# A change to a kernel

A Trainium2 kernel in raw Bass. Each change is traced through the code before it is run; then its result is given, and at the end why.

## The inputs

The reference program's inputs, by name, type and shape:

~~~text
L0_attn_x: float32 [8, 512, 128]
L0_attn_Wq: float32 [128, 128]
L0_attn_Wk: float32 [128, 128]
L0_attn_Wv: float32 [128, 128]
L0_ffn_Wqkv: float32 [6, 128, 3072]
L0_ffn_q_scale: float32 [6, 64]
L0_ffn_k_scale: float32 [6, 64]
L0_ffn_Wo: float32 [6, 1024, 128]
L0_ffn_ln_g: float32 [6, 128]
L0_ffn_ln_b: float32 [6, 128]
L0_ffn_W1: float32 [6, 128, 682]
L0_ffn_b1: float32 [6, 682]
L0_ffn_W2: float32 [6, 341, 128]
L0_ffn_b2: float32 [6, 128]
~~~

## The kernel

This version passes the check below. Parts that the changes do not touch are left out, as marked.

~~~python
from contextlib import ExitStack
import numpy as np
import concourse.bass as bass
from concourse import mybir
F32 = mybir.dt.float32
BF16 = mybir.dt.bfloat16
I32 = mybir.dt.int32
ALU = mybir.AluOpType
ACT = mybir.ActivationFunctionType
AX = mybir.AxisListType
P = 128
B, N, C = 8, 512, 128
# ... lines 13 to 20 left out
class Signal:
    def __init__(self, sem, per):
        self.sem, self.per = sem, per
    def at(self, batch, n):
        assert 1 <= n <= self.per
        return batch * self.per + self.per + n
    def before(self, batch):
        return batch * self.per + self.per
def rsqrt(eng, y, x, t, steps, batch, n):
    eng.tensor_scalar(y.bitcast(I32), x.bitcast(I32), -0.5, RSQRT_MAGIC, ALU.mult, ALU.add).then_inc(steps.sem, 1)
    for i in range(3):
        eng.wait_ge(steps.sem, steps.at(batch, n + 3 * i + 1))
        eng.tensor_tensor(t, y, y, ALU.mult).then_inc(steps.sem, 1)
        eng.wait_ge(steps.sem, steps.at(batch, n + 3 * i + 2))
        eng.scalar_tensor_tensor(t, t, -0.5, x, ALU.mult, ALU.mult).then_inc(steps.sem, 1)
        eng.wait_ge(steps.sem, steps.at(batch, n + 3 * i + 3))
        eng.scalar_tensor_tensor(y, t, 1.5, y, ALU.add, ALU.mult).then_inc(steps.sem, 1)
    eng.wait_ge(steps.sem, steps.at(batch, n + RSQRT_LINKS))
RSQRT_LINKS = 10
NORM_LINKS = RSQRT_LINKS + 2
def layernorm_part(nc, x_dram, ident_dram, X):
    with ExitStack() as ctx:
        sb = lambda n, s, d=F32: ctx.enter_context(nc.sbuf_tensor(n, s, d))
        sem = lambda n: ctx.enter_context(nc.semaphore(n))
        xt = sb("ln_xt", [P, B * T, C])
        xn = sb("ln_xn", [P, B * T, C])
        ident = sb("ln_ident", [P, P])
        stats = sb("ln_stats", [P, B * T, 6])
        mv = sb("ln_mv", [P, B * T, 2])
        var = sb("ln_var", [P, B * T])
        rstd = sb("ln_rstd", [P, B * T])
        tmp = sb("ln_tmp", [P, B * T])
        tr = ctx.enter_context(nc.psum_tensor("ln_tr", [P, 2, 512], F32))
        loaded, ident_loaded, normed, transposed, copied = (
            sem(n) for n in ("ln_loaded", "ln_ident_loaded", "ln_normed", "ln_transposed", "ln_copied"))
        chain = Signal(sem("ln_chain"), 3 + RSQRT_LINKS)
# ... lines 57 to 62 left out
        def _(dve):
            dve.sem_inc(chain.sem, chain.per)
            dve.wait_ge(loaded, 16)
            for i in range(B * T):
                last = dve.bn_stats(stats[:, i, :], xt[:, i, :])
            last.then_inc(chain.sem, 1)
            dve.wait_ge(chain.sem, chain.at(0, 1))
            for i in range(B * T):
                last = dve.bn_aggr(mv[:, i, :], stats[:, i, :])
            last.then_inc(chain.sem, 1)
# ... lines 73 to 75 left out
            rsqrt(dve, rstd[:], var[:], tmp[:], chain, 0, 3)
            for i in range(B * T):
                dve.tensor_scalar(xn[:, i, :], xt[:, i, :], mv[:, i, 0:1], rstd[:, i:i + 1],
                                  ALU.subtract, ALU.mult).then_inc(normed, 1)
        @block.tensor
        def _(pe):
            pe.wait_ge(ident_loaded, 16)
            for b in range(B):
# ... lines 84 to 86 left out
                for t in range(T):
                    last = pe.transpose(tr[:, b % 2, t * P:(t + 1) * P], xn[:, b * T + t, :], ident[:])
                last.then_inc(transposed, 1)
        @block.scalar
        def _(act):
            for b in range(B):
                act.wait_ge(transposed, b + 1)
                act.copy(X[:, b, 1:1 + N], tr[:, b % 2, :]).then_inc(copied, 1)
        @block.gpsimd
        def _(pool):
            pool.memset(X[:, :, 0:1], 0.0)
def global_attention_part(nc, x_dram, w_dram, rope_dram, ident_dram, X, sum_dram, parts_dram, maxes_dram):
    with ExitStack() as ctx:
        sb = lambda n, s, d=F32: ctx.enter_context(nc.sbuf_tensor(n, s, d))
        ps = lambda n, s, d=F32: ctx.enter_context(nc.psum_tensor(n, s, d))
        sem = lambda n: ctx.enter_context(nc.semaphore(n))
# ... lines 103 to 149 left out
        def place(h):
            return 64 * (h % 2), h // 2
        @block.sync
        def _(sp):
# ... lines 154 to 159 left out
            with sp.Fori(0, B) as b:
                sp.wait_ge(y_ready.sem, y_ready.before(b))
                sp.dma_start(xraw[:], x_dram[bass.ds(b, 1)].rearrange("o (t p) c -> p (o t) c", p=P)).then_inc(x_loaded.sem, 16)
                for a in range(2):
                    sp.wait_ge(parts_ready.sem, parts_ready.at(b, 3 * a + 3))
                    sp.dma_start(parts_dram[bass.ds(b, 1), :, a].rearrange("o p c n -> (o p) c n"), parts[:, a]).then_inc(parts_out[a].sem, 16)
                sp.wait_ge(st_ready.sem, st_ready.before(b))
                for a, dst in ((0, qs), (1, ks)):
                    sp.wait_ge(parts_out[a].sem, parts_out[a].at(b, 16))
                    for z in range(2):
                        for j, term in enumerate(TERMS):
                            at = 64 * z + GD * j
                            src = parts_dram[bass.ds(b, 1), :, a, term[a]].rearrange("o (hp z d) n -> z d (o hp) n", z=2, d=GD)
                            sp.dma_start(dst[at:at + GD], src[z]).then_inc(stacked.sem, 16)
                sp.wait_ge(m_steps.sem, m_steps.at(b, 6))
                sp.dma_start(maxes_dram[bass.ds(b, 1)].rearrange("o r c n -> (o r) c n"), mparts[:]).then_inc(m_out.sem, 16)
                sp.wait_ge(m_out.sem, m_out.at(b, 16))
                for z in range(2):
                    src = maxes_dram[bass.ds(b, 1)].rearrange("o (hp z t) c n -> z c (o hp) t n", z=2, t=T)[z]
# ... lines 179 to 181 left out
                sp.dma_start(sum_dram[bass.ds(b, 1)].rearrange("o (t p) c -> p (o t) c", p=P), y[:]).then_inc(stored.sem, 16)
            sp.wait_ge(stored.sem, stored.before(B))
        @block.tensor
        def _(pe):
# ... lines 186 to 188 left out
            with pe.Fori(0, B) as b:
# ... lines 190 to 196 left out
                for t in range(T):
                    last = pe.matmul(aux_ps[:, 0, t * P:(t + 1) * P], xa[:, t * P:(t + 1) * P], w[:, 4, :], start=True, stop=True)
                last.then_inc(proj_ready.sem, 1)
                pe.wait_ge(stacked.sem, stacked.at(b, stacked.per))
                for i in range(GH * T):
                    z, hp = place(i // T)
# ... lines 203 to 212 left out
                def pv(q):
# ... lines 214 to 217 left out
                    for c in range(4):
                        last = pe.matmul(pv_ps[32 * c:32 * c + 32, j % 2, :], va[:, kt, 4 * j + c, :],
                                         pt[:, (2 * q + c // 2) % 8, c % 2, :], start=(kt == 0), stop=(kt == T - 1),
                                         skip_group_check=True)
                    last.then_inc(pv_done.sem, 1)
                def out(j):
# ... lines 224 to 230 left out
                    for t in range(T):
                        last = pe.transpose(aux_ps[:, j % 2, t * P:(t + 1) * P], os[:, j % 2, t * P:(t + 1) * P], ident[:])
                    last.then_inc(ot_ready.sem, 1)
                pe.wait_ge(m_rows.sem, m_rows.at(b, m_rows.per))
                pe.wait_ge(v_ready.sem, v_ready.at(b, 1))
                for q in range(16):
                    j, kt = q // T, q % T
                    for c in range(4):
                        z, hp = place(4 * j + c)
# ... lines 240 to 253 left out
        def _(dve):
# ... lines 255 to 261 left out
            with dve.Fori(0, B) as b:
# ... lines 263 to 267 left out
                for i in range(GH * T):
                    dve.wait_ge(s_ready.sem, s_ready.at(b, i + 1))
                    dve.tensor_reduce(mx[:, i:i + 1], s_ps[:, i % 4, :], AX.X, ALU.max).then_inc(max_done.sem, 1)
# ... lines 271 to 291 left out
        def _(act):
# ... lines 293 to 295 left out
            with act.Fori(0, B) as b:
# ... lines 297 to 321 left out
        def _(pool):
            for s in (xa_ready, full_ready, y_ready):
                pool.sem_inc(s.sem, s.per)
            with pool.Fori(0, B) as b:
                pool.wait_ge(proj_ready.sem, proj_ready.before(b))
                pool.tensor_copy(xa[:], X[:, bass.ds(b, 1), 1:1 + N].rearrange("p o n -> p (o n)")).then_inc(xa_ready.sem, 1)
# ... lines 328 to 338 left out
LAYERS = 6
LH, LD = 16, 64
HALF = LD // 2
INNER = LH * LD
WIN = 32
NW = N // WIN
SPAN = 2 * WIN
HID = C * 4 * 2 // 3
CHUNKS = tuple((k, min(P, HID - k)) for k in range(0, HID, P))
NC_ = len(CHUNKS)
# ... lines 349 to 352 left out
def layers_part(nc, X, d):
    with ExitStack() as ctx:
        sb = lambda n, s, dt=F32: ctx.enter_context(nc.sbuf_tensor(n, s, dt))
        ps = lambda n, s, dt=F32: ctx.enter_context(nc.psum_tensor(n, s, dt))
        sem = lambda n: ctx.enter_context(nc.semaphore("ly_" + n))
# ... lines 358 to 385 left out
        kbd = sb("ly_kbd", [P, 2, 4, WIN + N])
# ... lines 387 to 395 left out
        rstd = sb("ly_rstd", [P, 3, T])
# ... lines 397 to 436 left out
        x1_done = signal("x1_done", 1)
        xf_done = signal("xf_done", 2)
        mean_ready = signal("mean_ready", 1)
        xc_done = signal("xc_done", 1)
        csq_done = signal("csq_done", 1)
        var_ready = signal("var_ready", 1)
        var_steps = signal("var_steps", 1 + RSQRT_LINKS)
        rb_ready = signal("rb_ready", 1)
        xg_done = signal("xg_done", 1)
        xn_done = signal("xn_done", 1)
        h_ready = signal("h_ready", 2 * NC_)
        gate_done = signal("gate_done", NC_)
        hid_done = signal("hid_done", NC_)
# ... lines 450 to 468 stand in the diff
        @block.sync
        def _(sp):
            for s in (core_loaded, raw_loaded, tail_loaded, kbd_loaded):
                sp.sem_inc(s.sem, s.per)
            one = lambda a, layer: a[bass.ds(layer, 1)] if not isinstance(layer, int) else a[layer:layer + 1]
            def load_core(layer):
                sp.dma_start(wqk[:], one(d["wqk"], layer).rearrange("o p u i c -> p (o u) i c")).then_inc(core_loaded.sem, 16)
                sp.dma_start(gains[:], one(d["gains"], layer).rearrange("o p c -> p (o c)")).then_inc(core_loaded.sem, 16)
            def load_raw(layer):
                sp.dma_start(wv_raw[:], one(d["wv"], layer).rearrange("o p h c -> p (o h) c")).then_inc(raw_loaded.sem, 16)
                sp.dma_start(wo_raw[:], one(d["wo"], layer).rearrange("o p h c -> p (o h) c")).then_inc(raw_loaded.sem, 16)
            def load_tail(layer):
                sp.dma_start(w1[:], one(d["w1"], layer).rearrange("o p c -> p (o c)")).then_inc(tail_loaded.sem, 16)
                sp.dma_start(w2[:], one(d["w2"], layer).rearrange("o p h c -> p (o h) c")).then_inc(tail_loaded.sem, 16)
                sp.dma_start(vec[:], one(d["vec"], layer).rearrange("o p c -> p (o c)")).then_inc(tail_loaded.sem, 16)
# ... lines 484 to 490 left out
            def new_layer(layer):
                if isinstance(layer, int) and layer == 0:
                    return
# ... lines 494 to 503 stand in the diff
                for g in range(UNITS):
                    sp.wait_ge(kn_done.sem, kn_done.at(n, 2 * g + 2))
                    for half in range(2):
                        for h in range(4):
                            sp.dma_start(kbd[32 * h:32 * h + 32, half, h, WIN:], kn[32 * h:32 * h + 32, half, :]).then_inc(kbd_loaded.sem, 16)
            layers(sp, body, new_layer, old_layer)
        @block.tensor
        def _(pe):
            for s in (mvo_ready, proj_ready, ns_ready, ss_ready, r_ready, s_ready, t_ready, xtr_ready, u_ready,
                      att_ready, mean_ready, var_ready, rb_ready, h_ready, ffn_ready):
                pe.sem_inc(s.sem, s.per)
# ... lines 515 to 523 stand in the diff
                    for i in tiles:
                        k = 4 * g + i - 2
                        if k < 0:
# ... lines 527 to 532 left out
                def square_sums(g):
                    if g == 0:
                        pe.wait_ge(kn_done.sem, kn_done.before(n))
                    else:
                        pe.wait_ge(kn_done.sem, kn_done.at(n, 2 * g))
                    pe.wait_ge(sq_done.sem, sq_done.at(n, 4 * g + 4))
                    for i in range(4):
                        last = pe.matmul(nr_ps[32 * i:32 * i + 32, :], heads[:], sq[:, i, :], start=True, stop=True)
                    last.then_inc(ns_ready.sem, 1)
                def sums_by_token(g):
                    pe.wait_ge(ns_copied.sem, ns_copied.at(n, g + 1))
                    for t in range(T):
                        last = pe.matmul(nr_ps[:, 8 * t:8 * t + 8], nsum[:, t * P:(t + 1) * P], pick[:], start=True, stop=True)
                    last.then_inc(ss_ready.sem, 1)
                def spread_norms(g):
                    pe.wait_ge(rn_steps.sem, rn_steps.at(n, (g + 1) * NORM_LINKS))
                    for t in range(T):
                        last = pe.transpose(nr_ps[:, t * P:(t + 1) * P],
                                            rnx[:, t].rearrange("p h d -> p (h d)"), ident[:])
                    last.then_inc(r_ready.sem, 1)
                def scores(g):
# ... lines 554 to 565 left out
                    for w in range(NW):
                        t, c = w // 4, w % 4
                        for half in range(2):
                            last = pe.matmul(st_ps[32 * c:32 * c + 32, t // 2, 256 * (t % 2):256 * (t % 2) + 256],
                                             qr[:, g % 2, half, WIN * w:WIN * w + WIN], kbd[:, half, :, WIN * w:WIN * w + SPAN],
                                             start=False, stop=(half == 1), skip_group_check=True)
                    last.then_inc(s_ready.sem, 1)
                def token_transposes(r):
                    if r == 0:
                        pe.wait_ge(s_scaled.sem, s_scaled.at(n, 2))
                    else:
                        pe.wait_ge(xtok_done.sem, xtok_done.at(n, 1))
                    for i in range(8):
                        w = 8 * r + i
                        for z in range(2):
                            last = pe.matmul(st_ps[64 * z:64 * z + SPAN, i // 4, (i % 4) * P:(i % 4 + 1) * P],
                                             xs[:, WIN * w:WIN * w + SPAN], ident[:], start=True, stop=True)
                    last.then_inc(xtr_ready.sem, 1)
                def prob_transposes(g, n=n):
# ... lines 585 to 592 left out
                    for hp in range(2):
                        for t in range(T):
                            last = pe.transpose(st_ps[:, hp, t * P:(t + 1) * P], sx[:, g % 2, t, 2 * hp:2 * hp + 2, :], ident[:])
                    last.then_inc(t_ready.sem, 1)
                def attend(*ks):
                    for k in ks:
                        if k == 0:
                            pe.wait_ge(pt_done.sem, pt_done.at(m, 4))
                            pe.wait_ge(xtok_done.sem, xtok_done.at(m, 2))
                            pe.wait_ge(hid_done.sem, hid_done.before(m))
                            pe.wait_ge(gate_done.sem, gate_done.before(m))
# ... lines 604 to 611 left out
                def combine(r, half):
                    if half == 0:
                        pe.wait_ge(u_copied.sem, u_copied.at(m, 4 * r + 4))
                        if r == 0:
                            pe.wait_ge(x2_done.sem, x2_done.before(m))
                    for h in range(8 * half, 8 * half + 8):
                        last = pe.matmul(to_ps[:, P * r:P * r + P], mvo[:, h, :], u[:, h, r % 2], start=(h == 0), stop=(h == LH - 1),
                                         skip_group_check=True)
                    if half:
                        last.then_inc(att_ready.sem, 1)
                def value_output():
                    pe.wait_ge(raw_loaded.sem, raw_loaded.at(fresh, raw_loaded.per))
                    pe.wait_ge(u_copied.sem, u_copied.before(n))
                    for j in range(2):
                        if j:
                            pe.wait_ge(mvo_copied.sem, mvo_copied.at(fresh, 2))
# ... lines 628 to 633 left out
                                    mm.then_inc(mvo_ready.sem, 1)
                    pe.wait_ge(mvo_copied.sem, mvo_copied.at(fresh, 4))
                def mean():
# ... lines 637 to 648 stand in the diff
                def hidden(c):
# ... lines 650 to 712 stand in the diff
            for s in (prod_done, rn_steps, kn_done, s_scaled, s_max, p_sum,
                      x1_done, xc_done, var_steps, xg_done, hid_done, x2_done, rot_ready):
                dve.sem_inc(s.sem, s.per)
# ... lines 716 to 719 left out
            def new_layer(layer):
                dve.wait_ge(core_loaded.sem, core_loaded.at(layer, core_loaded.per))
                for i in range(8):
# ... lines 723 to 731 stand in the diff
                        for table, k in unit_tables(i):
                            if g == 0:
                                dve.wait_ge(rot_done.sem, rot_done.before(n))
                            elif i % 2 == 0:
                                dve.wait_ge(rot_done.sem, rot_done.at(n, 4 * (g - 1) + i + 2))
                            dve.tensor_tensor(prod[:, k, :], pj_ps[:, i % 2, :], rot[:, table, :], ALU.mult).then_inc(prod_done.sem, 1)
                def norms(g):
                    dve.wait_ge(ss_ready.sem, ss_ready.at(n, g + 1))
                    if g >= 2:
                        dve.wait_ge(r_ready.sem, r_ready.at(n, g - 1))
                    done = g * NORM_LINKS
                    dve.tensor_scalar(ss[:], nr_ps[:, 0:8 * T].rearrange("p (t k) -> p t k", k=8), TINY, None, ALU.max).then_inc(rn_steps.sem, 1)
                    dve.wait_ge(rn_steps.sem, rn_steps.at(n, done + 1))
                    rsqrt(dve, rn[:, g % 2], ss[:], rt[:], rn_steps, n, done + 1)
                    dve.tensor_copy(rnx[:], rn[:, g % 2, :, 4:8].unsqueeze(3).to_broadcast([P, T, 4, HALF])).then_inc(rn_steps.sem, 1)
                def scale_keys(g):
                    dve.wait_ge(r_ready.sem, r_ready.at(n, g + 1))
                    if g == 0:
                        dve.wait_ge(kbd_loaded.sem, kbd_loaded.before(n))
                    else:
                        dve.wait_ge(kbd_loaded.sem, kbd_loaded.at(n, 16 * 8 * g))
# ... lines 753 to 759 stand in the diff
                    else:
                        dve.wait_ge(t_ready.sem, t_ready.before(n))
                    dve.tensor_tensor(sx[:, g % 2], st_ps[:].rearrange("p b (t h k) -> p (b t) h k", h=4, k=SPAN),
# ... lines 763 to 768 left out
                    dve.tensor_reduce(smax[:, g % 2], sx[:, g % 2], AX.X, ALU.max).then_inc(s_max.sem, 1)
                def prob_sums(g, n=n):
                    dve.wait_ge(p_exp.sem, p_exp.at(n, g + 1))
                    if g >= 2:
                        dve.wait_ge(p_ready.sem, p_ready.at(n, g - 1))
                    else:
                        dve.wait_ge(p_ready.sem, p_ready.before(n))
# ... lines 776 to 829 stand in the diff
            for s in (xs_ready, xf_done, sq_done, ns_copied, p_exp, pt_done, xtok_done, u_copied, csq_done, xn_done, mvo_copied, gate_done):
# ... lines 831 to 844 stand in the diff
                    act.wait_ge(x1_done.sem, x1_done.at(m, 1))
                    act.wait_ge(xc_done.sem, xc_done.before(m))
                    for dst, src in shifts(xf[:], tail_place):
                        act.copy(dst, src.rearrange("p o n -> p (o n)")).then_inc(xf_done.sem, 1)
                def squares(g, *tiles):
                    for i in tiles:
                        act.wait_ge(proj_ready.sem, proj_ready.at(n, 4 * g + i + 1))
                        if i == 0:
                            if g == 0:
                                act.wait_ge(ns_ready.sem, ns_ready.before(n))
                            else:
                                act.wait_ge(ns_ready.sem, ns_ready.at(n, g))
                        act.activation(sq[:, i, :], pj_ps[:, i % 2, :], ACT.Square).then_inc(sq_done.sem, 1)
                def copy_sums(g):
                    act.wait_ge(ns_ready.sem, ns_ready.at(n, g + 1))
                    if g == 0:
                        act.wait_ge(ss_ready.sem, ss_ready.before(n))
                    else:
                        act.wait_ge(ss_ready.sem, ss_ready.at(n, g))
                    act.copy(nsum[:], nr_ps[:]).then_inc(ns_copied.sem, 1)
                def exponentials(g, n=n):
                    act.wait_ge(s_less.sem, s_less.at(n, g + 1))
                    act.activation(sx[:, g % 2], sx[:, g % 2], ACT.Exp).then_inc(p_exp.sem, 1)
                def copy_probs(g, n=n):
                    act.wait_ge(t_ready.sem, t_ready.at(n, g + 1))
                    if g == 0:
                        act.wait_ge(u_ready.sem, u_ready.before(n))
                    act.copy(pt[:, :, 2 * g:2 * g + 2, :].rearrange("p w h q -> p h w q"),
                             st_ps[:].rearrange("p h (w q) -> p h w q", q=WIN)).then_inc(pt_done.sem, 1)
                def copy_tokens(r):
                    act.wait_ge(xtr_ready.sem, xtr_ready.at(n, r + 1))
                    if r == 0:
                        act.wait_ge(u_ready.sem, u_ready.before(n))
                    act.copy(xtok[:, 8 * r:8 * r + 8, :].rearrange("p w c -> p (w c)"), st_ps[:].rearrange("p b x -> p (b x)")).then_inc(xtok_done.sem, 1)
                def take_u(*ks):
                    for k in ks:
                        if k % 2 == 0:
                            if k < 4:
                                act.wait_ge(att_ready.sem, att_ready.before(m))
                            else:
                                act.wait_ge(att_ready.sem, att_ready.at(m, k // 2 - 1))
                        for z in range(2):
                            act.wait_ge(u_ready.sem, u_ready.at(m, 2 * k + z + 1))
                            act.copy(u[:].rearrange("p (h z) r w q -> p z r w h q", z=2)[:, z, k // 2 % 2, 2 * (k % 2):2 * (k % 2) + 2],
                                     ta_ps[:, z, :].rearrange("p (w h q) -> p w h q", w=2, q=WIN)).then_inc(u_copied.sem, 1)
                def copy_mvo():
                    for j in range(2):
                        for z in range(2):
                            act.wait_ge(mvo_ready.sem, mvo_ready.at(fresh, 2 * j + z + 1))
                            act.copy(mvo[:].rearrange("p (j h z) c -> p j z h c", j=2, z=2)[:, j, z],
# ... lines 895 to 944 stand in the diff
                        if i < 2:
                            if g < 2:
                                pool.wait_ge(s_ready.sem, s_ready.before(n))
# ... lines 948 to 950 left out
                        else:
                            if g == 0:
                                pool.wait_ge(kn_done.sem, kn_done.before(n))
                            else:
                                pool.wait_ge(kn_done.sem, kn_done.at(n, 2 * g))
# ... lines 956 to 962 stand in the diff
                def normal_probs(g, n=n):
# ... lines 964 to 974 stand in the diff
        sb = lambda n, s: ctx.enter_context(nc.sbuf_tensor(n, s, F32))
        sem = lambda n: ctx.enter_context(nc.semaphore(n))
        part = sb("fi_part", [P, B * T, C])
        res = sb("fi_res", [P, B * T, C])
        ident = sb("fi_ident", [P, P])
        xt = sb("fi_xt", [P, 2, N])
        tr = ctx.enter_context(nc.psum_tensor("fi_tr", [P, 2, 512], F32))
# ... lines 982 to 985 left out
        def _(sp):
            sp.dma_start(part[:], rows(sum_dram)).then_inc(loaded, 16)
            sp.dma_start(ident[:], ident_dram).then_inc(loaded, 16)
            for b in range(B):
                sp.wait_ge(added, b + 1)
                sp.dma_start(rows(out_dram)[:, b * T:(b + 1) * T], res[:, b * T:(b + 1) * T]).then_inc(stored, 16)
            sp.wait_ge(stored, 16 * B)
        @block.scalar
        def _(act):
            for b in range(B):
                if b >= 2:
                    act.wait_ge(transposed, b - 1)
                act.copy(xt[:, b % 2, :], X[:, b, 1:1 + N]).then_inc(copied, 1)
        @block.tensor
        def _(pe):
            pe.wait_ge(loaded, 32)
            for b in range(B):
# ... lines 1003 to 1005 left out
                for t in range(T):
                    last = pe.transpose(tr[:, b % 2, t * P:(t + 1) * P], xt[:, b % 2, t * P:(t + 1) * P], ident[:])
                last.then_inc(transposed, 1)
        @block.vector
        def _(dve):
            dve.wait_ge(loaded, 32)
            for b in range(B):
# ... lines 1013 to 1015 left out
def program(nc, a):
    with nc.sbuf_tensor("x_all", [P, B, 1 + N], F32) as X:
        layernorm_part(nc, a["x"], a["ident"], X)
        global_attention_part(nc, a["x"], a["ga_w"], a["ga_rope"], a["ident"], X, a["sum"], a["ga_parts"], a["ga_maxes"])
        layers_part(nc, X, a)
        final_part(nc, a["sum"], a["ident"], X, a["out"])
# ... lines 1022 to 1036 left out
def score_mask():
# ... lines 1038 to 1040 left out
    first = (np.arange(P)[:, None] >= WIN) | (k[None] >= WIN)
    m = np.zeros((P, T, 4, SPAN), np.float32)
    m[:] = np.where(seen, 0, MASKED)[:, None, None]
    m[:, 0] = np.where(seen & first, 0, MASKED)[:, None]
# ... lines 1045 to 1060 left out
def laid_out(i):
# ... lines 1062 to 1064 left out
    qkv = a["L0_ffn_Wqkv"].reshape(LAYERS, C, 3, LH, LD)
    qk = qkv[:, :, :2].reshape(LAYERS, C, 2, UNITS, 4, 2, HALF).transpose(0, 1, 3, 2, 5, 4, 6)
    pair = lambda m: m.reshape(LAYERS, LH // 2, P, C).transpose(0, 2, 1, 3)
    w2 = np.zeros((LAYERS, NC_, P, C), np.float32)
    vec = np.zeros((LAYERS, P, NVEC), np.float32)
# ... lines 1070 to 1073 left out
    gains = np.stack([np.tile(a["L0_ffn_" + name].reshape(LAYERS, 2, HALF)[:, half], (1, 4))
                      for name in ("q_scale", "k_scale") for half in range(2)], axis=2)
    vec[:, :, V_G], vec[:, :, V_BLN], vec[:, :, V_B2] = a["L0_ffn_ln_g"], a["L0_ffn_ln_b"], a["L0_ffn_b2"]
    return {
        "x": a["L0_attn_x"],
        "ga_w": np.stack([wq, wq[:, swap], wk, wk[:, swap], wv], axis=1),
        "wqk": qk.reshape(LAYERS, C, UNITS, 4, P),
        "wv": pair(qkv[:, :, 2].reshape(LAYERS, C, INNER).transpose(0, 2, 1)),
# ... lines 1082 to 1087 left out
def kernel(**inputs):
# ... lines 1089 to 1097 left out
    for n, shape, dt, kind in (("sum", (B, N, C), F32, "Internal"), ("ga_parts", (B, P, 2, 3, N), BF16, "Internal"),
                               ("ga_maxes", (B, GH * T, 3, P), BF16, "Internal"), ("out", (B, N, C), F32, "ExternalOutput")):
# ... lines 1100 to 1103 left out
~~~

## The check

Each version is built for the chip and then run in the instruction-level simulator with its race detector on. The run must end, and the outputs must be finite and agree with the reference within bounds. A version can fail by a data race, a semaphore race, a deadlock, NaN or inf, wrong values, a read of memory that it has not written, or a refusal by the build. The simulator fills memory that was never written with NaN and refuses most reads of bytes that still belong to an earlier tile.

## Change 1, to the kernel above

~~~diff
--- before.py
+++ after.py
@@ -450,19 +450,26 @@
         ffn_ready = signal("ffn_ready", 1)
         x2_done = signal("x2_done", 1)
         block = ctx.enter_context(nc.Block())
-        def layers(eng, body, new_layer=lambda layer: None, old_layer=lambda layer, n: None):
+        def layers(eng, body, new_layer=lambda layer: None, old_layer=lambda layer: None):
+            last = LAYERS - 1
+            def middle(layer):
+                with eng.Fori(2, B) as b:
+                    n = layer * B + b
+                    body((n, b), (n - 1, b - 1), (n - 2, b - 2, layer), None)
             new_layer(0)
-            body((0, 0), None, 0)
-            with eng.Fori(0, LAYERS - 1) as layer:
-                with eng.Fori(1, B) as b:
-                    body((layer * B + b, b), (layer * B + b - 1, b - 1, layer), None)
+            body((0, 0), None, None, 0)
+            body((1, 1), (0, 0), None, None)
+            with eng.Fori(0, last) as layer:
+                middle(layer)
+                n = layer * B + B
                 new_layer(layer + 1)
-                body((layer * B + B, 0), (layer * B + B - 1, B - 1, layer), layer + 1)
-                old_layer(layer, layer * B + B)
-            first = (LAYERS - 1) * B
-            with eng.Fori(1, B) as b:
-                body((b + first, b), (b + first - 1, b - 1, LAYERS - 1), None)
-            body(None, (first + B - 1, B - 1, LAYERS - 1), None)
+                body((n, 0), (n - 1, B - 1), (n - 2, B - 2, layer), layer + 1)
+                body((n + 1, 1), (n, 0), (n - 1, B - 1, layer), None)
+                old_layer(layer)
+            middle(last)
+            n = LAYERS * B
+            body(None, (n - 1, B - 1), (n - 2, B - 2, last), None)
+            body(None, None, (n - 1, B - 1, last), None)
         def unit_tables(i):
             k, upper = i // 2, i % 2
             return ((4 * k + 1, 4 * k + 1), (4 * k + 2, 4 * k + 2)) if upper else ((4 * k, 4 * k), (4 * k + 3, 4 * k + 3))
@@ -494,10 +501,10 @@
                 sp.wait_ge(proj_ready.sem, proj_ready.at(layer * B - 1, proj_ready.per))
                 load_core(layer)
                 load_raw(layer)
-            def old_layer(layer, n):
-                sp.wait_ge(x2_done.sem, x2_done.before(n))
+            def old_layer(layer):
+                sp.wait_ge(x2_done.sem, x2_done.before(layer * B + B))
                 load_tail(layer + 1)
-            def body(core, tail, fresh):
+            def body(core, tail, ffn, fresh):
                 if core is None:
                     return
                 n, _ = core
@@ -515,9 +522,10 @@
             pe.wait_ge(consts, 16 * 7)
             def new_layer(layer):
                 pe.wait_ge(core_loaded.sem, core_loaded.at(layer, core_loaded.per))
-            def body(core, tail, fresh):
+            def body(core, tail, ffn, fresh):
                 n, place = core or (None, None)
-                m, tail_place, layer = tail or (None, None, None)
+                m, tail_place = tail or (None, None)
+                q, ffn_place, layer = ffn or (None, None, None)
                 def project(g, *tiles):
                     if g == 0:
                         pe.wait_ge(xs_ready.sem, xs_ready.at(n, 2))
@@ -637,12 +645,12 @@
                     pe.wait_ge(xf_done.sem, xf_done.at(m, 2))
                     pe.matmul(ta_ps[:, 0, :], ones[:], xf[:], start=True, stop=True).then_inc(mean_ready.sem, 1)
                 def variance():
-                    pe.wait_ge(csq_done.sem, csq_done.at(m, 1))
+                    pe.wait_ge(csq_done.sem, csq_done.at(q, 1))
                     for t in range(T):
                         last = pe.matmul(ta_ps[:, 1, t:t + 1], csq[:, t * P:(t + 1) * P], ones[:, 0:1], start=True, stop=True)
                     last.then_inc(var_ready.sem, 1)
                 def spread_rstd():
-                    pe.wait_ge(var_steps.sem, var_steps.at(m, 1 + RSQRT_LINKS))
+                    pe.wait_ge(var_steps.sem, var_steps.at(q, 1 + RSQRT_LINKS))
                     for t in range(T):
                         last = pe.transpose(ta_ps[:, 0, t * P:(t + 1) * P], rstd[:, 1, t:t + 1].to_broadcast([P, P]), ident[:])
                     last.then_inc(rb_ready.sem, 1)
@@ -650,63 +658,66 @@
                     k, w = CHUNKS[c]
                     if c == 0:
                         pe.wait_ge(tail_loaded.sem, tail_loaded.at(layer, tail_loaded.per))
-                        pe.wait_ge(xn_done.sem, xn_done.at(m, 1))
+                        pe.wait_ge(xn_done.sem, xn_done.at(q, 1))
                     for side in (1, 0):
                         if c:
                             used = gate_done if side else hid_done
-                            pe.wait_ge(used.sem, used.at(m, c))
+                            pe.wait_ge(used.sem, used.at(q, c))
                         pe.matmul(ta_ps[0:w, side, :], w1[:, side * HID + k:side * HID + k + w], csq[:],
                                   start=True, stop=True).then_inc(h_ready.sem, 1)
                 def down(c):
                     k, w = CHUNKS[c]
-                    pe.wait_ge(hid_done.sem, hid_done.at(m, c + 1))
+                    pe.wait_ge(hid_done.sem, hid_done.at(q, c + 1))
                     if c == 0:
-                        pe.wait_ge(x1_done.sem, x1_done.at(m, 1))
+                        pe.wait_ge(x1_done.sem, x1_done.at(q, 1))
                     last = pe.matmul(to_ps[:], w2[0:w, c, :], hid[0:w, c, :], start=(c == 0), stop=(c == NC_ - 1), skip_group_check=True)
                     if c == NC_ - 1:
                         last.then_inc(ffn_ready.sem, 1)
-                C_, T_ = core is not None, tail is not None
+                C_, T_, F_ = core is not None, tail is not None, ffn is not None
                 if C_: project(0, 0, 1)
+                if F_: variance()
+                if C_: project(0, 2, 3)
+                if F_: spread_rstd()
                 if T_: prob_transposes(2, m)
-                if C_: project(0, 2, 3); square_sums(0); sums_by_token(0)
-                if T_: prob_transposes(3, m); attend(0, 1)
-                if C_: spread_norms(0)
-                if T_: attend(2)
-                if C_: project(1, 0)
-                if T_: attend(3)
-                if C_: project(1, 1)
-                if T_: combine(0, 0); combine(0, 1)
-                if C_: project(1, 2)
+                if C_: square_sums(0)
+                if F_: hidden(0)
+                if C_: sums_by_token(0); project(1, 0)
+                if F_: hidden(1)
+                if C_: project(1, 1); spread_norms(0); project(1, 2)
+                if T_: prob_transposes(3, m)
+                if F_: hidden(2)
+                if C_: project(1, 3)
+                if F_: down(0); down(1); down(2)
+                if T_: attend(0)
+                if C_: square_sums(1)
+                if T_: attend(1)
+                if C_: sums_by_token(1)
+                if T_: attend(2, 3)
+                if C_: scores(0); spread_norms(1); project(2, 0)
+                if T_: combine(0, 0)
+                if C_: project(2, 1)
+                if T_: combine(0, 1)
+                if C_: project(2, 2)
+                if T_: attend(4)
+                if C_: project(2, 3)
+                if T_: attend(5)
+                if C_: square_sums(2)
                 if T_: combine(1, 0)
-                if C_: project(1, 3)
-                if T_: combine(1, 1)
-                if C_: square_sums(1)
-                if T_: attend(4)
-                if C_: scores(0); sums_by_token(1)
-                if T_: attend(5); combine(2, 0)
-                if C_: spread_norms(1); project(2, 0)
+                if C_: sums_by_token(2)
+                if T_: combine(1, 1); attend(6)
+                if C_: scores(1); spread_norms(2); project(3, 0)
+                if T_: attend(7)
+                if C_: project(3, 1); token_transposes(0); project(3, 2)
+                if T_: combine(2, 0)
+                if C_: project(3, 3); token_transposes(1); square_sums(3)
                 if T_: combine(2, 1)
-                if C_: project(2, 1)
-                if T_: attend(6)
-                if C_: project(2, 2)
-                if T_: attend(7)
-                if C_: project(2, 3); square_sums(2); scores(1); sums_by_token(2)
+                if C_: sums_by_token(3); prob_transposes(0)
                 if T_: combine(3, 0)
-                if C_: token_transposes(0); spread_norms(2)
+                if C_: scores(2); spread_norms(3)
                 if T_: combine(3, 1)
                 if fresh is not None: value_output()
-                if C_: token_transposes(1); prob_transposes(0); project(3, 0, 1)
+                if C_: prob_transposes(1); scores(3)
                 if T_: mean()
-                if C_: project(3, 2, 3); square_sums(3)
-                if T_: variance()
-                if C_: scores(2); sums_by_token(3)
-                if T_: spread_rstd()
-                if C_: spread_norms(3)
-                if T_: hidden(0)
-                if C_: prob_transposes(1)
-                if T_: hidden(1)
-                if C_: scores(3)
-                if T_: hidden(2); down(0); down(1); down(2)
             layers(pe, body, new_layer)
         @block.vector
         def _(dve):
@@ -723,9 +734,10 @@
                     table, gain = 2 * (i // 4) + i % 2, 2 * (i // 4) + (0, 1, 1, 0)[i % 4]
                     dve.tensor_scalar(rot[:, i, :], tables[:, table, :], gains[:, gain:gain + 1], None, ALU.mult).then_inc(rot_ready.sem, 1)
                 dve.wait_ge(rot_ready.sem, rot_ready.at(layer, 8))
-            def body(core, tail, fresh):
+            def body(core, tail, ffn, fresh):
                 n, place = core or (None, None)
-                m, tail_place, layer = tail or (None, None, None)
+                m, tail_place = tail or (None, None)
+                q, ffn_place, layer = ffn or (None, None, None)
                 def products(g, *tiles):
                     for i in tiles:
                         dve.wait_ge(sq_done.sem, sq_done.at(n, 4 * g + i + 1))
@@ -753,7 +765,7 @@
                     dve.wait_ge(rot_done.sem, rot_done.at(n, 4 * g + 4))
                     for half in range(2):
                         dve.tensor_tensor(kn[:, half, :], kr[:, half, :], nr_ps[:], ALU.mult).then_inc(kn_done.sem, 1)
-                def scale_scores(g):
+                def scale_scores(g, n=n):
                     dve.wait_ge(s_ready.sem, s_ready.at(n, g + 1))
                     if g >= 2:
                         dve.wait_ge(t_ready.sem, t_ready.at(n, g - 1))
@@ -776,54 +788,57 @@
                     dve.tensor_reduce(rsum[:, g % 2], sx[:, g % 2], AX.X, ALU.add).then_inc(p_sum.sem, 1)
                     dve.wait_ge(p_sum.sem, p_sum.at(n, 2 * g + 1))
                     dve.reciprocal(rsum[:, g % 2], rsum[:, g % 2]).then_inc(p_sum.sem, 1)
-                xb = None if tail is None else X[:, bass.ds(tail_place, 1), 1:1 + N].rearrange("p o n -> p (o n)")
+                batch = lambda place: X[:, bass.ds(place, 1), 1:1 + N].rearrange("p o n -> p (o n)")
                 def attention_sum():
                     dve.wait_ge(att_ready.sem, att_ready.at(m, 4))
+                    xb = batch(tail_place)
                     dve.tensor_tensor(xb, to_ps[:], xb, ALU.add).then_inc(x1_done.sem, 1)
                 def centre():
                     dve.wait_ge(mean_ready.sem, mean_ready.at(m, 1))
                     dve.tensor_tensor(xc[:], xf[:], ta_ps[:, 0, :], ALU.subtract).then_inc(xc_done.sem, 1)
                 def deviation():
-                    dve.wait_ge(var_ready.sem, var_ready.at(m, 1))
+                    dve.wait_ge(var_ready.sem, var_ready.at(q, 1))
                     dve.tensor_scalar(rstd[:, 0, :], ta_ps[:, 1, 0:T], EPS, None, ALU.add).then_inc(var_steps.sem, 1)
-                    dve.wait_ge(var_steps.sem, var_steps.at(m, 1))
-                    rsqrt(dve, rstd[:, 1, :], rstd[:, 0, :], rstd[:, 2, :], var_steps, m, 1)
+                    dve.wait_ge(var_steps.sem, var_steps.at(q, 1))
+                    rsqrt(dve, rstd[:, 1, :], rstd[:, 0, :], rstd[:, 2, :], var_steps, q, 1)
                 def normalise():
-                    dve.wait_ge(rb_ready.sem, rb_ready.at(m, 1))
+                    dve.wait_ge(rb_ready.sem, rb_ready.at(q, 1))
                     dve.wait_ge(tail_loaded.sem, tail_loaded.at(layer, tail_loaded.per))
                     dve.scalar_tensor_tensor(csq[:], xc[:], vec[:, V_G:V_G + 1], ta_ps[:, 0, :], ALU.mult, ALU.mult).then_inc(xg_done.sem, 1)
                 def gated(c):
                     k, w = CHUNKS[c]
-                    dve.wait_ge(h_ready.sem, h_ready.at(m, 2 * c + 2))
-                    dve.wait_ge(gate_done.sem, gate_done.at(m, c + 1))
+                    dve.wait_ge(h_ready.sem, h_ready.at(q, 2 * c + 2))
+                    dve.wait_ge(gate_done.sem, gate_done.at(q, c + 1))
                     if c == 0:
-                        dve.wait_ge(ffn_ready.sem, ffn_ready.before(m))
+                        dve.wait_ge(ffn_ready.sem, ffn_ready.before(q))
                     dve.scalar_tensor_tensor(hid[0:w, c, :], ta_ps[0:w, 0, :], vec[0:w, V_B1 + c:V_B1 + c + 1], gate[0:w, c % 2, :],
                                              ALU.add, ALU.mult).then_inc(hid_done.sem, 1)
                 def ffn_sum():
-                    dve.wait_ge(ffn_ready.sem, ffn_ready.at(m, 1))
-                    dve.wait_ge(xf_done.sem, xf_done.at(m, 2))
+                    dve.wait_ge(ffn_ready.sem, ffn_ready.at(q, 1))
+                    dve.wait_ge(xf_done.sem, xf_done.at(q, 2))
+                    xb = batch(ffn_place)
                     dve.scalar_tensor_tensor(xb, to_ps[:], vec[:, V_B2:V_B2 + 1], xb, ALU.add, ALU.add).then_inc(x2_done.sem, 1)
-                C_, T_ = core is not None, tail is not None
-                if C_: products(0, 0, 1, 2)
+                C_, T_, F_ = core is not None, tail is not None, ffn is not None
+                if T_: scale_scores(3, m)
+                if C_: products(0, 0, 1)
+                if F_: deviation()
+                if C_: products(0, 2)
+                if F_: normalise()
+                if C_: products(0, 3); norms(0)
+                if F_: gated(0)
                 if T_: prob_sums(3, m)
-                if C_: products(0, 3); norms(0); scale_keys(0); products(1, 0, 1, 2, 3)
-                if C_: norms(1); scale_scores(0); scale_keys(1)
-                if C_: products(2, 0, 1); prob_sums(0); products(2, 2, 3)
-                if C_: norms(2); scale_scores(1); scale_keys(2)
+                if C_: products(1, 0, 1); scale_keys(0)
+                if F_: gated(1)
+                if C_: products(1, 2)
+                if F_: gated(2)
+                if C_: products(1, 3)
+                if F_: ffn_sum()
+                if C_: norms(1); scale_keys(1); scale_scores(0); products(2, 0, 1); prob_sums(0); products(2, 2, 3)
+                if C_: norms(2); scale_keys(2); scale_scores(1); products(3, 0, 1, 2); prob_sums(1); products(3, 3); norms(3)
                 if T_: attention_sum()
-                if C_: products(3, 0, 1)
+                if C_: scale_keys(3); scale_scores(2)
                 if T_: centre()
-                if C_: products(3, 2, 3); prob_sums(1)
-                if T_: deviation()
-                if C_: norms(3)
-                if T_: normalise()
-                if C_: scale_scores(2); scale_keys(3)
-                if T_: gated(0); gated(1)
-                if C_: scale_scores(3)
-                if T_: gated(2)
                 if C_: prob_sums(2)
-                if T_: ffn_sum()
             layers(dve, body, new_layer)
         @block.scalar
         def _(act):
@@ -831,14 +846,15 @@
                 act.sem_inc(s.sem, s.per)
             act.wait_ge(init, 2)
             shifts = lambda dst, b: ((dst[0:64], X[0:64, bass.ds(b, 1), 1:1 + N]), (dst[64:128], X[64:128, bass.ds(b, 1), 0:N]))
-            def body(core, tail, fresh):
+            def body(core, tail, ffn, fresh):
                 n, place = core or (None, None)
-                m, tail_place, layer = tail or (None, None, None)
+                m, tail_place = tail or (None, None)
+                q, ffn_place, layer = ffn or (None, None, None)
                 def tokens():
                     act.wait_ge(proj_ready.sem, proj_ready.before(n))
                     act.wait_ge(xtr_ready.sem, xtr_ready.before(n))
-                    if tail is not None:
-                        act.wait_ge(x2_done.sem, x2_done.before(m))
+                    if ffn is not None:
+                        act.wait_ge(x2_done.sem, x2_done.before(q))
                     for dst, src in shifts(xs[:, WIN:], place):
                         act.copy(dst, src.rearrange("p o n -> p (o n)")).then_inc(xs_ready.sem, 1)
                 def ffn_tokens():
@@ -895,50 +911,59 @@
                                      ta_ps[:, z, :].rearrange("p (h c) -> p h c", c=P)).then_inc(mvo_copied.sem, 1)
                 def centred_squares():
                     act.wait_ge(xc_done.sem, xc_done.at(m, 1))
+                    act.wait_ge(h_ready.sem, h_ready.before(m))
                     act.activation(csq[:], xc[:], ACT.Square).then_inc(csq_done.sem, 1)
                 def add_bias():
-                    act.wait_ge(xg_done.sem, xg_done.at(m, 1))
+                    act.wait_ge(xg_done.sem, xg_done.at(q, 1))
                     act.activation(csq[:], csq[:], ACT.Identity, bias=vec[:, V_BLN:V_BLN + 1]).then_inc(xn_done.sem, 1)
                 def gates(c):
                     k, w = CHUNKS[c]
-                    act.wait_ge(h_ready.sem, h_ready.at(m, 2 * c + 1))
+                    act.wait_ge(h_ready.sem, h_ready.at(q, 2 * c + 1))
                     if c == 0:
-                        act.wait_ge(hid_done.sem, hid_done.before(m))
+                        act.wait_ge(hid_done.sem, hid_done.before(q))
                     if c >= 2:
-                        act.wait_ge(hid_done.sem, hid_done.at(m, c - 1))
+                        act.wait_ge(hid_done.sem, hid_done.at(q, c - 1))
                     act.activation(gate[0:w, c % 2, :], ta_ps[0:w, 1, :], ACT.Gelu, bias=vec[0:w, V_B1 + NC_ + c:V_B1 + NC_ + c + 1]).then_inc(gate_done.sem, 1)
-                C_, T_ = core is not None, tail is not None
-                if C_: tokens(); squares(0, 0, 1)
-                if T_: exponentials(3, m); copy_probs(2, m)
-                if C_: squares(0, 2, 3); copy_sums(0)
-                if T_: copy_probs(3, m); take_u(0, 1, 2)
+                C_, T_, F_ = core is not None, tail is not None, ffn is not None
+                if C_: tokens(); squares(0, 0, 1, 2)
+                if T_: exponentials(3, m)
+                if C_: squares(0, 3)
+                if F_: add_bias()
+                if T_: copy_probs(2, m)
+                if C_: copy_sums(0)
+                if F_: gates(0)
                 if C_: squares(1, 0)
-                if T_: take_u(3)
-                if C_: squares(1, 1, 2, 3); copy_sums(1)
-                if T_: take_u(4, 5)
-                if C_: squares(2, 0, 1)
+                if F_: gates(1)
+                if C_: squares(1, 1, 2)
+                if T_: copy_probs(3, m)
+                if F_: gates(2)
+                if C_: squares(1, 3)
+                if T_: take_u(0)
+                if C_: copy_sums(1)
+                if T_: take_u(1, 2, 3)
+                if C_: squares(2, 0, 1); exponentials(0); squares(2, 2)
+                if T_: take_u(4)
+                if C_: squares(2, 3)
+                if T_: take_u(5)
+                if C_: copy_sums(2)
                 if T_: take_u(6)
-                if C_: exponentials(0); squares(2, 2)
+                if C_: squares(3, 0)
                 if T_: take_u(7)
-                if C_: squares(2, 3); copy_sums(2); copy_tokens(0)
+                if C_: squares(3, 1); copy_tokens(0); squares(3, 2); exponentials(1); squares(3, 3); copy_tokens(1); copy_sums(3); copy_probs(0)
                 if fresh is not None: copy_mvo()
-                if C_: copy_tokens(1); copy_probs(0)
                 if T_: ffn_tokens()
-                if C_: squares(3, 0, 1); exponentials(1); squares(3, 2, 3)
+                if C_: copy_probs(1)
                 if T_: centred_squares()
-                if C_: copy_sums(3)
-                if T_: add_bias(); gates(0)
-                if C_: copy_probs(1)
-                if T_: gates(1); gates(2)
                 if C_: exponentials(2)
             layers(act, body)
         @block.gpsimd
         def _(pool):
             for s in (rot_done, s_less, p_ready):
                 pool.sem_inc(s.sem, s.per)
-            def body(core, tail, fresh):
+            def body(core, tail, ffn, fresh):
                 n, place = core or (None, None)
-                m, tail_place, layer = tail or (None, None, None)
+                m, tail_place = tail or (None, None)
+                q, ffn_place, layer = ffn or (None, None, None)
                 def rotate(g, *tiles):
                     for i in tiles:
                         pool.wait_ge(prod_done.sem, prod_done.at(n, 8 * g + 4 * (i // 2) + 4))
@@ -956,7 +981,7 @@
                             dst = kr[:, i % 2, :]
                         k = 2 * i
                         pool.tensor_tensor(dst, prod[:, k, :], prod[:, k + 1, :], ALU.add if i % 2 else ALU.subtract).then_inc(rot_done.sem, 1)
-                def less_max(g):
+                def less_max(g, n=n):
                     pool.wait_ge(s_max.sem, s_max.at(n, g + 1))
                     pool.tensor_tensor(sx[:, g % 2], sx[:, g % 2], smax[:, g % 2].unsqueeze(3).to_broadcast([P, T, 4, SPAN]),
                                        ALU.subtract).then_inc(s_less.sem, 1)
@@ -964,11 +989,12 @@
                     pool.wait_ge(p_sum.sem, p_sum.at(n, 2 * g + 2))
                     pool.tensor_tensor(sx[:, g % 2], sx[:, g % 2], rsum[:, g % 2].unsqueeze(3).to_broadcast([P, T, 4, SPAN]),
                                        ALU.mult).then_inc(p_ready.sem, 1)
-                C_, T_ = core is not None, tail is not None
-                if C_: rotate(0, 0, 1)
+                C_, T_, F_ = core is not None, tail is not None, ffn is not None
+                if T_: less_max(3, m)
+                if C_: rotate(0, 0, 1, 2, 3)
                 if T_: normal_probs(3, m)
-                if C_: rotate(0, 2, 3); rotate(1, 0, 1, 2, 3); less_max(0); rotate(2, 0, 1); normal_probs(0); rotate(2, 2, 3)
-                if C_: less_max(1); rotate(3, 0, 1, 2, 3); normal_probs(1); less_max(2); less_max(3); normal_probs(2)
+                if C_: rotate(1, 0, 1, 2, 3); less_max(0); rotate(2, 0, 1); normal_probs(0); rotate(2, 2, 3)
+                if C_: less_max(1); rotate(3, 0, 1); normal_probs(1); rotate(3, 2, 3); less_max(2); normal_probs(2)
             layers(pool, body)
 def final_part(nc, sum_dram, ident_dram, X, out_dram):
     with ExitStack() as ctx:
~~~

### Trace

1. The diff, hunk by hunk.
 - `layers`: three-deep pipeline; `body(core, tail, ffn, fresh)`; tail lags by one batch, ffn by two; `old_layer(layer)` loses `n`.
 - sync: `old_layer` waits `x2_done.before(layer * B + B)`.
 - tensor: `variance`, `spread_rstd`, `hidden`, `down` move from `m` to `q`; new issue order over `ta_ps`, `to_ps`, `st_ps`, `nr_ps`, `pj_ps`.
 - vector: `scale_scores(3, m)` moves into the tail; deviation, normalise, gated, ffn_sum use `q`; `batch(place)`.
 - scalar: `tokens` waits `x2_done.before(q)`; `centred_squares` gains `h_ready.before(m)`; gates and add_bias use `q`.
 - gpsimd: `less_max(3, m)` moves to the next body.

2. Signal arithmetic. `at(batch, n) = batch*per + per + n` and `before(batch) = batch*per + per`, so `before(k)` means batches 0..k-1 are complete. The lags: body at core n runs tail m=n-1 and ffn q=n-2.

3. Do the calls cover each index once? Head: cores 0, 1, tail 0. `middle(0)`: b=2..7, cores 2..7, tails 1..6, ffn 0..5. Then n=8: (8,0),(7,7),(6,6); then (9,1),(8,0),(7,7, layer 0). `middle(1)`: core 10, tail 9, ffn 8. The end: `middle(5)` reaches core 47, tail 46, ffn 45; n=48 gives tail 47, ffn 46, then ffn 47. All 48 are met once. `batch(place)` and `shifts` use `bass.ds` with an int or an expression, as the old calls did.

4. Is X[b] finished before the next layer reads it? Core 8 (place 0) needs batch 0's `ffn_sum`, q=0, done at core 2. Core 9 needs q=1. `tokens` waits `x2_done.before(q)`, q=n-2, so batches up to n-3 are done; place b needs n-8. Closed by that wait.

5. Weights. `value_output` is issued in body n=8 with fresh=1, after that body's `attend(7)` and `combine(3, 1)` for m=7. Body 9 has tail m=8, layer 1. `mvo` is therefore switched after tail 7 and before tail 8. Its `ta_ps` writes follow `u_copied.before(n)`, n=8, covering m=7. The ffn of layer 0 runs to q=7 in body 9; `old_layer` then waits `before(8)`, so x2 of q=7 is done, and `load_tail` follows. `hidden` for q=8 in body 10 waits `tail_loaded.at(1, per)`. The order agrees.

6. `ta_ps` users in PE order: variance(bank 1), spread_rstd(bank 0), hidden(0..2), attend, value_output, mean(bank 0). Mean of m is written in body m+1; `centre` reads it, `xc_done` follows, `csq_done` follows that. In body m+2 `variance` waits `csq_done.at(q,1)`, hence centre has read bank 0. `spread_rstd` waits var_steps, so bank 1 was read. Hidden(0) writes bank 1, then bank 0, after `xn_done.at(q,1)`, which follows `xg_done`, so normalise has read bank 0. Then attend(0) waits `hid_done.before(m)` and `gate_done.before(m)`: m=q+1, so q's gates and hid are complete. Those waits were printed in the unchanged code and cover exactly q.

7. Mean against attend: attend's last `ta_ps` banks are read by `take_u(7)`. Combine(3, 0) waits `u_copied.at(m, 16)`, so mean comes after it. In a fresh body `value_output` ends with `mvo_copied.at(fresh, 4)`. Mean also waits `xf_done.at(m, 2)`.

8. `to_ps`: combine for m starts after `down` of q=m-1 in the same body. Combine(0,0) waits `x2_done.before(m)`, so ffn_sum q has read it. Then the attention sum is read for `x1_done`; `down(0)` in the next body waits `x1_done.at(q,1)`. `down` writes the whole bank with start at c=0. Deadlock check: combine(0,0) needs ffn_sum, which DVE issues after `products(1, 3)`; that needs PE `project(1, 3)`, issued before combine. Fine.

9. `csq`: centred_squares(m) writes in body m+1, after add_bias/hidden of q=m-1 in that body. The added `h_ready.before(m)` covers PE reads for q=m-1. In body m+2, normalise(q) writes csq after rb_ready, which is after variance; add_bias after it. `xc` for q is read by normalise in body q+2; centre(m=q+1) writes it later on the same DVE queue, in the same body. `centred_squares` of q read xc before `csq_done`, which `variance` waited for, followed by `rb_ready`. That in-order write after normalise's read is closed further: centre waits mean(q+1), behind hidden via `xn_done`, behind `xg_done`.

10. `xf`: `ffn_tokens` for m waits `x1_done.at(m,1)` and `xc_done.before(m)`; PE's mean(m-1) precedes centre(m-1). X reads: attention_sum(m) on place m writes X; tokens for other places do not overlap. ffn_sum writes place q after `xf_done.at(q,2)`.

11. `st_ps` is the delicate place. PE order of its uses in the new body: prob_transposes(2,m), prob_transposes(3,m), scores(0), scores(1), token_transposes(0,1), prob_transposes(0), scores(2), prob_transposes(1), scores(3). `scores(3)` of core n stays in `st_ps` until `scale_scores(3, m)` opens the next body on DVE. prob_transposes(2,m) overwrites it. Its printed body leaves out lines 585 to 592, which hold its waits. Does any printed chain order it? It must wait `p_ready.at(m, 3)` for its own data, g=2; that does not follow scale_scores(3). An `s_scaled.at(n, 4)` style wait may be among the eight hidden lines. In the old order, scale_scores(3) preceded prob_sums(2) on DVE, so `p_ready.at(n, 3)` alone implied the scores had been read. In the new order prob_sums(2) precedes scale_scores(3).

12. Does anything else between order them? PE before prob_transposes(2,m): project(0,0,1), variance, project(0,2,3), spread_rstd. project(0,2) waits that pj_ps bank 0 was consumed: lines 527 to 532 are left out, but the pj_ps[:, 0] read is by DVE's `products(0, 0)`, issued after scale_scores(3, m) on DVE. Reuse of that bank requires `prod_done` for tile 0. The VectorE queue is strict FIFO, and a held start or DRAIN keeps the next op from starting before the pipe empties; still, a prod_done increment fires on a later instruction than scale_scores on that queue. With ffn, `spread_rstd` waits var_steps, also later on DVE. So core bodies order it; body(None, 47, 46) has F_, so `spread_rstd` orders it there too. Body (1,1),(0,0) has project(0,2).

13. `scale_scores(3,m)` DVE waits: s_ready and t_ready.at(m,2), prob_transposes(1), issued in the prior PE body. `sx[:, 1]`: prob g=1 was transposed, so g=3 may write. scale_scores(0) of core n has g<2 and waits `t_ready.before(n)`, all four of m, issued earlier on PE. Pool's rotate for i<2, g<2 waits `s_ready.before(n)`, complete from the prior body.

14. Cycle test at the body start. PE project(0,0) → ACT squares(0,0) → DVE products. DVE first does scale_scores(3), needing PE scores(3) already issued. ACT runs squares(0,0,1,2) before exponentials(3): squares(0,2) needs project(0,2), needing products(0,0), available. PE prob_transposes(2) needs normal_probs(2) in the previous Pool body; DVE prob_sums(2) waits p_exp(3rd), issued last in ACT's body. PE prob_transposes(3) sits after project(1,2); normal_probs(3) follows rotate(0,3), fed by products(0,3). DVE prob_sums(3) is behind gated(0): needs hidden(0) on PE, behind square_sums(0), and gates(0) on ACT, behind copy_sums(0) and copy_probs(2). norms(0) before gated(0) on DVE needs sums_by_token(0), which PE issues after hidden(0); hidden(0) needs add_bias and normalise, both before. No cycle.

15. Continuing: project(1,0) needs pj_ps bank 0, freed by products(0,2). hidden(1) waits gate_done and hid_done 1: gated(0) follows norms(0), served. project(1,2) needs products(1,0), before scale_keys(0), fine; spread_norms(0) needs norms(0). ACT `copy_probs(3)` before squares(1,3) matches PE. ACT gates(2) waits hid_done 1, and hidden(2) waits both after gated(1), which needs scale_keys(0), whose r_ready precedes. square_sums(1) waits kn_done from scale_keys(0). take_u(0) before copy_sums(1): attend(0) precedes square_sums(1). attend(2,3) needs ta_ps freed by take_u(1,2), in order. scores(0) needs scale_keys(0) and kbd; spread_norms(1) needs norms(1).

16. Later part: PE token_transposes(0) waits `s_scaled.at(n, 2)`; s_scaled after scale_scores(1), DVE before products(3,0). PE issues it after project(3,1), available. project(3,2) needs products(3,0); fine. ACT squares(3,1), copy_tokens(0), squares(3,2), exponentials(1): agrees. prob_transposes(0) needs normal_probs(0) and `xtok_done`. `xtok` and `pt` overwrites wait `u_ready.before(n)`, with attend(7) issued earlier on PE. scores(2) needs scale_keys(2) and room after copy_probs(0); DVE scale_keys(3) precedes scale_scores(2) and needs spread_norms(3), which PE issues after scores(2). prob_transposes(1) waits normal_probs(1). Attention_sum on DVE needs combine(3,1), before value_output. No cycle; `spread_norms(3)` comes before prob_transposes(1).

17. The forecast is a pass. The riskiest access is prob_transposes(2, m) over the unread scores of g=3 in `st_ps`, closed by project(0,2) and by `var_steps.at(q, 1 + RSQRT_LINKS)`, both behind `scale_scores(3, m)` on DVE. The hidden waits of `scores` and `prob_transposes` leave some doubt.

Verdict before the run: it passes the check (chance of passing: 71 in 100).

### Result

The version passed the check.

## Why change 1 passed

A near version failed with a data race:

~~~text
RaceCondition: Single-core race (core 0)
WRITE(ly_kbd) without proper synchronization with prior op READ(ly_kbd) which is PE instruction #1803, but this WRITE is only synchronized with PE instructions through #1800. The current op is SDMA packets on HWDGE queue of SP (qSPDynamicHW) engines 0,1,2,3,4,5,6,7,8,9,10,11,12,13,14,15 (#387 on engine 0).
Prior Instruction I-2202 :  PE Matmult out=[dt.float32@ly_st_ps_set:[[1024, 32], [1, 256]]] in=[dt.float32@ly_kbd_set:[[4352, 128], [544, 4], [1, 64]], dt.float32@ly_qr_set:[[2048, 128], [1, 32]]] start_tensor_calc=False stop_tensor_calc=False tile_size=(128, 32) tile_position=(0, 0) 
[cut]
~~~

From that version to this one (the hunks that bear on the fault; 3 others are left out):

~~~diff
--- before.py
+++ after.py
@@ -693,5 +694,5 @@
                 if C_: sums_by_token(1)
                 if T_: attend(2, 3)
-                if C_: spread_norms(1); scores(0); project(2, 0)
+                if C_: scores(0); spread_norms(1); project(2, 0)
                 if T_: combine(0, 0)
                 if C_: project(2, 1)
@@ -705,5 +706,5 @@
                 if C_: sums_by_token(2)
                 if T_: combine(1, 1); attend(6)
-                if C_: spread_norms(2); scores(1); project(3, 0)
+                if C_: scores(1); spread_norms(2); project(3, 0)
                 if T_: attend(7)
                 if C_: project(3, 1); token_transposes(0); project(3, 2)
@@ -712,10 +713,10 @@
                 if T_: combine(2, 1)
                 if C_: sums_by_token(3); prob_transposes(0)
-                if T_: combine(3, 0); combine(3, 1)
+                if T_: combine(3, 0)
+                if C_: scores(2); spread_norms(3)
+                if T_: combine(3, 1)
                 if fresh is not None: value_output()
-                if C_: spread_norms(3); scores(2); prob_transposes(1)
+                if C_: prob_transposes(1); scores(3)
                 if T_: mean()
-                if C_: scores(3)
-                if T_: variance()
             layers(pe, body, new_layer)
         @block.vector
~~~

The weakest place is `kbd`, a single buffer that SP refills for every group g. SP waits only `kn_done.at(n, 2 * g + 2)`, and no printed SP wait names the reads by `scores(g - 1)`. `kn_done` comes from `scale_keys(g)`, which waits `r_ready.at(n, g + 1)`, raised by the last transpose of `spread_norms(g)`. That protects `kbd` only if `scores(g - 1)` is ahead of `spread_norms(g)` on TensorE. The Trainium skill's PSUM page states that matmuls complete in program order, and its TensorE page makes a transpose a matmul.

The new version keeps this order: `scores(0); spread_norms(1)`, `scores(1); spread_norms(2)`, `scores(2); spread_norms(3)`. The next body's `spread_norms(0)` follows `scores(3)`. The kernel before the change also had each `scores` first.

The near version swapped the three pairs, so `r_ready` could rise before the scores matmuls had read `kbd`. Its message names this hazard: an SP DMA write to `ly_kbd` against a PE matmul read of `ly_kbd` and `ly_qr`, PE #1803, synchronised only through #1800. #1800 is likely the last transpose of `spread_norms`. The group is not named. The rule comes from the code's wait chain and is confirmed by the message.

On a chip. No chip run of this version is shown, and a pass in the simulator leaves that open.

The trace in hindsight. The forecast was right, but its central reason missed the riskiest place. Step 15 treats `kbd` only as an input ("scores(0) needs scale_keys(0) and kbd"). No step asks what keeps SP's next refill from overtaking those reads, and step 17 names `st_ps` instead. 

Steps 11, 12 and 16 rest in part on left-out waits, of `prob_transposes` and `project`. Step 12 also leans on DRAIN, which the Trainium skill's VectorE page qualifies: a next op that is not held starts earlier. The `var_steps` and `project(0, 2, 3)` chain is plausible, and the pass settles step 17's doubt about `scores` and `prob_transposes` for the simulator. Steps 14 to 16, which find no cycle, agree with the run having ended.

To carry over. When a change reorders matmul groups on TensorE, list each single buffer whose refill is ordered only through another group's semaphore, and check that its readers are still issued before the instruction that raises that semaphore.
